# A change to a kernel

A Trainium2 kernel in raw Bass. Each change is traced through the code before it is run; then its result is given, and at the end why.

## The inputs

From the reference program:

~~~python
kernel_name = 'mk_flamingo_gated_d4_seqx_r8_ae5a50'
~~~

The reference program's inputs, by name, type and shape:

~~~text
x: float32 [4, 256, 128]
ctx_1024: float32 [4, 256, 128]
mask_BxS2_ff1: float32 [4, 256]
mask_BxS2_ik0: int32 [4, 256]
g_xattn: float32 [4]
g_ffn: float32 [4]
L0_xattn_Wq: float32 [128, 128]
L0_xattn_bq: float32 [128]
L0_xattn_Wk: float32 [128, 128]
L0_xattn_bk: float32 [128]
L0_xattn_Wv: float32 [128, 128]
L0_xattn_bv: float32 [128]
L0_xattn_Er: float32 [256, 8]
L0_ffn_Wr: float32 [128, 8]
L0_ffn_br: float32 [8]
L0_ffn_W1: float32 [8, 128, 512]
L0_ffn_b1: float32 [8, 512]
L0_ffn_W2: float32 [8, 128, 512]
L0_ffn_b2: float32 [8, 512]
L0_ffn_W3: float32 [8, 512, 128]
L0_ffn_b3: float32 [8, 128]
L1_xattn_Wq: float32 [128, 128]
L1_xattn_bq: float32 [128]
L1_xattn_Wk: float32 [128, 128]
L1_xattn_bk: float32 [128]
L1_xattn_Wv: float32 [128, 128]
L1_xattn_bv: float32 [128]
L1_ffn_clip_x: float32 [1]
L1_ffn_clip_down: float32 [1]
L1_ffn_w_gate: float32 [352, 128]
L1_ffn_w_up: float32 [352, 128]
L1_ffn_w_down: float32 [128, 352]
L2_xattn_WQ: float32 [128, 128]
L2_xattn_WK: float32 [128, 128]
L2_xattn_WV: float32 [128, 128]
L2_xattn_WO: float32 [128, 128]
L2_ffn_W1: float32 [8, 128, 256]
L2_ffn_b1: float32 [8, 256]
L2_ffn_W2: float32 [8, 256, 128]
L2_ffn_b2: float32 [8, 128]
L2_ffn_Wg: float32 [128, 8]
L2_ffn_bg: float32 [8]
L3_xattn_gamma_x: float32 [128]
L3_xattn_beta_x: float32 [128]
L3_xattn_gamma_l: float32 [128]
L3_xattn_beta_l: float32 [128]
L3_xattn_Wq: float32 [128, 512]
L3_xattn_Wkv: float32 [128, 1024]
L3_xattn_Wo: float32 [512, 128]
L3_ffn_gate_w: float32 [128, 8]
L3_ffn_Wu: float32 [8, 128, 32]
L3_ffn_Wv: float32 [8, 128, 32]
L3_ffn_Wo: float32 [8, 32, 128]
~~~

## The kernel

This version passes the check below. Parts that the changes do not touch are left out, as marked.

~~~python
from contextlib import ExitStack
import concourse.bass as bass
import numpy as np
from concourse import mybir
F32 = mybir.dt.float32
BF16 = mybir.dt.bfloat16
F32R = mybir.dt.float32r
U32 = mybir.dt.uint32
I32 = mybir.dt.int32
ALU = mybir.AluOpType
ACT = mybir.ActivationFunctionType
AX = mybir.AxisListType
P = 128
NB, S, D = 4, 256, 128
NT = NB * S // P
TOK = NB * S
NH, DH = 16, 8
NPART = 3
# ... lines 19 to 21 left out
CI, NI = 88, 4
# ... lines 23 to 28 left out
TAKE_AT = {0: (12, 14, 14, 16), 2: (8, 9, 11, 12)}
JOBS = {0: 8, 2: 4}
TURN, WEIGH = 2, 3
WIDE = 96
NB8 = 16 * NH3 * (DH3 + 1) + WIDE - (DH3 + 1)
# ... lines 34 to 44 stand in the diff
UNITS3 = [(2 * b + s, 2 * c + k, 1, 512) for b in range(NB) for c in range(4) for s in range(2) for k in range(2)]
N8, N1, N3 = len(UNITS8), len(UNITS1), len(UNITS3)
BASE = {0: 0, 1: N8, 2: N8 + N1, 3: 2 * N8 + N1}
UNITS = {0: UNITS8, 1: UNITS1, 2: UNITS8, 3: UNITS3}
LAST = {k: [i for i, u in enumerate(v) if i + 1 == len(v) or v[i + 1][0] != u[0]] for k, v in UNITS.items()}
GROUPS = {0: 0, 1: 8, 2: 12, 3: 20}
COPIER = ["V"] * (2 * N8 + N1) + ["AV"[i % 2] for i in range(N3)]
# ... lines 52 to 55 left out
def _plan_misc():
    m = []
    def add(name, n, who):
        m.extend((f"{name}.{i}", who) for i in range(n))
# ... lines 60 to 67 stand in the diff
        if i in EXTRA:
            m.append((EXTRA[i], "V" if EXTRA[i][0] == "v" else "A"))
    add("ln1", 2, "A"); add("router0", 1, "V"); add("cwT0", 2, "A"); add("yT0", 2, "V")
    add("v2", 2, "A"); add("ln2", 2, "A"); add("q1", 2, "A"); add("mean", 2, "A")
    add("wgT", 1, "A"); add("wuT", 1, "A"); add("wdT", 1, "A"); add("wdrow", 1, "A"); add("ln3", 2, "A")
    add("lnc", 2, "A"); add("xmax", 1, "V"); add("hmax", 1, "V")
    add("ln4", 2, "A"); add("q2", 2, "A")
    add("oT2", 2, "A"); add("wo2", 2, "V")
    add("ln5", 2, "A"); add("router2", 1, "V"); add("cwT2", 2, "A"); add("yT2", 2, "V")
    m.extend((f"kc.{c}.{n}", "A") for c in range(4) for n in range(2))
    add("vc", NT, "A")
    add("ln8", 2, "V")
    for c in range(4):
        for n in range(2):
            m.append((f"kl.{c}.{n}", "A")); m.append((f"q3.{c}.{n}", "A"))
    for t in range(NT):
        m.append((f"vl.{t}", "AV"[t % 2]))
    for r in range(ROUNDS3 + TAIL3):
        for behind, names in ((0, "rb.0 rb.1"), (1, "wo3"), (3, "ln9"), (4, "router3 uv.0"), (5, "uv.1"), (8, "sT"),
                              (9, "y3")):
            b = _batch3(r, behind)
            for name in names.split() if b is not None else ():
                name, _, t = name.partition(".")
                m.append((f"{name}.{2 * b + int(t)}" if t else f"{name}.{b}", "A" if name in ("rb", "ln9", "sT") else "V"))
# ... lines 92 to 95 left out
def build(nc, I, out):
    with ExitStack() as ctx:
        def sb(name, shape, dt=F32):
            return ctx.enter_context(nc.sbuf_tensor(name, shape, dt))
        def sem(name):
            return ctx.enter_context(nc.semaphore(name))
        def dram(name, shape, dt):
            return nc.dram_tensor(name, shape, dt, kind="Internal").ap()
# ... lines 104 to 108 left out
        cnT = sb("cnT", [P, TOK])
        arenaA = sb("arenaA", [P, 16384])
        QS = arenaA[0:STACK, 0:8192].bitcast(BF16).rearrange("p (b h t) -> p b h t", b=NB, h=NH)
        KS = arenaA[0:STACK, 8192:16384].bitcast(BF16).rearrange("p (b h t) -> p b h t", b=NB, h=NH)
# ... lines 113 to 120 stand in the diff
            return nc.alloc_sbuf_tensor_at(name, shape, F32R, offset=at)
        wh = place("wh", at_b, [P, 2, 1536])
        wl = place("wl", at_b + 4 * 3072, [P, 2, 1536])
        hh = place("hh", at_b + 4 * 6144, [P, 2, 512])
        hl = place("hl", at_b + 4 * 7168, [P, 2, 512])
        k2f = ctxr[:].rearrange("p t d -> p (t d)")
        k2parts = arenaB[:, 6144:7680].bitcast(BF16).rearrange("p (a t) -> p a t", a=NPART)
        k1f = cnT
        hh_more, hl_more = place("hh_more", at_b + 4 * 512, [P, 2, 512]), place("hl_more", at_b + 4 * 2048, [P, 2, 512])
        h1 = arenaB[:, 0:4096].rearrange("p (c t) -> p c t", c=NI)
        h1q = arenaB[:, 4096:6144].bitcast(BF16).rearrange("p (c t) -> p c t", c=NI)
        VX = arenaB[:, 0:8320].rearrange("p (k h e) -> p k h e", k=16, h=NH3)
# ... lines 133 to 148 left out
        v9 = sb("v9", [P, NT * NH * (DH + 1) + WIDE])
        V9 = v9[:, 0:NT * NH * (DH + 1)].rearrange("p (t h e) -> p t h e", t=NT, h=NH)
        VA = sb("VA", [P, NT, D + 1])
        Sx = sb("Sx", [P, 2, 512])
# ... lines 153 to 158 stand in the diff
        erp = sb("erp", [STACK, NPART, S], BF16)
        erf = sb("erf", [STACK, S])
        ES = sb("ES", [STACK, S], BF16)
        mk2 = sb("mk2", [P, NT])
# ... lines 163 to 197 left out
        def arrives(name, tile, group):
            group = group or name
            if group not in group_sem:
                group_sem[group] = sem("ld_" + group)
# ... lines 202 to 225 left out
        wg = load("wg", [CI, NI, D], group="ffn1"); wu = load("wu", [CI, NI, D], group="ffn1")
        wd = load("wd", [D, NI * CI], group="ffn1")
        lnp = load("lnp", [D, 4], group="layer3small")
        wr3 = load("wr3", [D, E], group="layer3small")
        def load_late(name, at, n):
            return arrives(name, arenaA[:, 12288 + at:12288 + at + n], "layer3")
        wq3, wkv3 = load_late("wq3", 0, 512), load_late("wkv3", 512, 1024)
        wo3 = load_late("wo3", 2048, 512).rearrange("p (c d) -> p c d", c=4)
        wuv = load_late("wuv", 2560, 512)
        wf3 = load_late("wf3", 3072, 256).rearrange("p (c d) -> p c d", c=2)
        ps = ctx.enter_context(nc.psum_tensor("ps", [P, 8, 512], F32))
        SC = [ps[:, 0, :], ps[:, 1, :]]
# ... lines 238 to 244 stand in the diff
        ld_x0, ld_x, ld_ctx, ld_er, ld_mrow = (sem("ld_" + n) for n in ("x0", "x", "ctx", "er", "mrow"))
        ld_ctxT = [sem(f"ld_ctxT{n}") for n in range(2)]
        stats_ready, moments_ready, variance_ready = sem("stats_ready"), sem("moments_ready"), sem("variance_ready")
        rstd_ready, rows_normed, x_updated = sem("rstd_ready"), sem("rows_normed"), sem("x_updated")
        misc_ready, misc_emptied_v, misc_emptied_a = sem("misc_ready"), sem("misc_emptied_v"), sem("misc_emptied_a")
        v_step, g_step = sem("v_step"), sem("g_step")
        nbq_ready, gates_ready = sem("nbq_ready"), sem("gates_ready")
        sig_exp, pool_consts, rinv_ready = sem("sig_exp"), sem("pool_consts"), sem("rinv_ready")
        kparts_ready, qparts_ready = sem("kparts_ready"), sem("qparts_ready")
# ... lines 254 to 261 stand in the diff
        probsT_copied = {"V": sem("probsT_copied_v"), "A": sem("probsT_copied_a")}
        weights_scaled = sem("weights_scaled")
        xmax_ready, hmax_ready, xq_ready = sem("xmax_ready"), sem("hmax_ready"), sem("xq_ready")
        hscale_ready, hclipped = sem("hscale_ready"), sem("hclipped")
        hq_ready0, hq_ready1 = sem("hq_ready0"), sem("hq_ready1")
        l1_gate, l1_silu, l1_up, l1_hidden, l1_down = (sem("l1_" + n) for n in ("gate", "silu", "up", "hidden", "down"))
        router_in, router_exp, cw_ready = sem("router_in"), sem("router_exp"), sem("cw_ready")
        moe = {l: {n: sem(f"moe{l}_{n}") for n in ("gate", "act", "up", "mixed", "hi", "lo", "down", "raw0", "raw1",
                                                   "w_hi", "w_lo", "x_hi", "x_lo", "weighed", "summed")} for l in (0, 2)}
        cw_stored, cw_loaded = sem("cw_stored"), [sem(f"cw_loaded{e}") for e in range(E)]
        rope_in, rope_done, vones = sem("rope_in"), sem("rope_done"), sem("vones")
        swapped = [sem(f"swapped{c}") for c in range(4)]
        heads_ready, pair_hi, pair_lo = sem("heads_ready"), sem("pair_hi"), sem("pair_lo")
        silu3, s3_ready, out_stored = sem("silu3"), sem("s3_ready"), sem("out_stored")
# ... lines 276 to 279 left out
        def emptied(eng, name):
            i = AT[name]
            eng.wait_ge(misc_emptied_v if MISC[i][1] == "V" else misc_emptied_a, EMPTIED[i])
        def filled(eng, name):
            eng.wait_ge(misc_ready, AT[name] + 1)
            return MB[AT[name] % 2]
        def copied(eng, u):
            eng.wait_ge(probsT_copied[COPIER[u]], sum(c == COPIER[u] for c in COPIER[:u + 1]))
        def rows_of(b):
            return slice(S * b, S * b + S)
# ... lines 290 to 296 left out
        def experts_taken(layer, j):
            at, first = TAKE_AT[layer][0:2], TAKE_AT[layer][2:4]
            return [(e, n) for e in range(E) for n in range(2) if j == (JOBS[layer] * e + at[n] if e else first[n])]
# ... lines 300 to 311 left out
        def _(sp):
            def fetch(name, ap):
                sp.dma_start(loads[name][0][:], ap).then_inc(loads[name][1], 16)
            xd, rows = I["x"].rearrange("(t p) d -> p t d", p=P), slice(2, NT)
            sp.dma_start(x[:, 0:2, :], xd[:, 0:2, :]).then_inc(ld_x0, 16)
            fetch("front", I["front"])
            sp.dma_start(x[:, rows, :], xd[:, rows, :]).then_inc(ld_x, 16)
            sp.dma_start(ctxT[:, 0:512], I["ctxT"][:, 0:512]).then_inc(ld_ctxT[0], 16)
            sp.dma_start(erf[:], I["er72"]).then_inc(ld_er, 16)
            sp.dma_start(ctxT[:, 512:1024], I["ctxT"][:, 512:1024]).then_inc(ld_ctxT[1], 16)
# ... lines 322 to 324 left out
            def store_queries(n, b):
                sp.wait_ge(qparts_ready, NPART * (NB * n + b + 1))
                sp.dma_start(qpd[n, b].rearrange("a d h t -> (d h) a t"), qparts[:, :, rows_of(b)]) \
                    .then_inc(qp_stored[b], 16)
            def store_keys(n, b):
                sp.wait_ge(kparts_ready, 2 * n + b // 2 + 1)
                for a in range(NPART):
                    sp.dma_start(kpd[n, b, :, a], (k2parts if n else kparts)[:, a, rows_of(b)]) \
                        .then_inc(kp_stored[b], 16)
            def stack_queries(n, b):
                sp.wait_ge(qp_stored[b], 16 * (n + 1))
                src = bass.AP(qpd.tensor, qpd[n, b].offset, [[NH * S, NPART * DH], [0, NPART], [1, NH * S]])
                sp.dma_start(QS[:, b].rearrange("p h t -> p (h t)"), src).then_inc(qs_loaded[b], 16)
            def stack_keys(n, b):
                sp.wait_ge(kp_stored[b], 16 * NPART * (n + 1))
                for a in range(NPART):
                    src = bass.AP(kpd.tensor, kpd[n, b].offset, [[NH * S, NPART * DH], [1, NH * S]])
                    sp.dma_start(KS[NPART * DH * a:NPART * DH * (a + 1), b].rearrange("p h t -> p (h t)"), src) \
                        .then_inc(ks_loaded[b], 16)
            def experts(layer, e):
                m, s = moe[layer], e % 2
                if e >= 2:
                    sp.wait_ge(m["w_lo"], PIECES[layer] * (e - 1))
                if layer == 0:
                    sp.dma_start(ring[:, s, 0:512], I["f1"][e]).then_inc(m[f"raw{s}"], 16)
                    sp.dma_start(ring[:, s, 512:1024], I["f2"][e]).then_inc(m[f"raw{s}"], 16)
                    sp.dma_start(ring[:, s, 1024:1536].rearrange("p (c d) -> p c d", c=4),
                                 I["f3"][e].rearrange("(c p) d -> p c d", p=P)).then_inc(m[f"raw{s}"], 16)
                else:
                    sp.dma_start(ring[:, s, 0:256], I["g1"][e]).then_inc(m[f"raw{s}"], 16)
                    sp.dma_start(ring[:, s, 256:512].rearrange("p (c d) -> p c d", c=2),
                                 I["g2"][e].rearrange("(c p) d -> p c d", p=P)).then_inc(m[f"raw{s}"], 16)
            def store_coefficients(i, layer):
                emptied(sp, f"cwT{layer}.1")
                sp.dma_start(cwd[i], cwT[:]).then_inc(cw_stored, 16)
                sp.wait_ge(cw_stored, 16 * (i + 1))
            def spread_coefficients(i, e):
                if e < E:
                    sp.dma_start(cwB[:, e, :], cwd[i, e].partition_broadcast(P)).then_inc(cw_loaded[e], 16)
# ... lines 364 to 406 stand in the diff
                fetch(n, I[n])
            for n in ("br0", "br2"):
                fetch(n, I[n].partition_broadcast(P))
            experts(0, 1)
            for b in range(NB):
                store_keys(1, b)
            for n in ("wq1", "wq2", "wv2", "wo2", "maski", "wr2", "gb1", "gb2"):
                fetch(n, I[n])
            sp.dma_start(ctxr[:], I["ctx"].rearrange("(t p) d -> p t d", p=P)).then_inc(ld_ctx, 16)
# ... lines 416 to 418 left out
            sp.wait_ge(scores_ready, N8)
            for b in range(NB):
                stack_keys(1, b)
# ... lines 422 to 427 left out
            sp.wait_ge(moe[0]["up"], JOBS[0] * E)
            sp.dma_start(closed, I["mrow"].partition_broadcast(P)).then_inc(ld_mrow, 16)
            for b in range(NB + 1):
                if b < NB:
                    store_queries(1, b)
                if b >= 1:
                    stack_queries(1, b - 1)
            experts(2, 0)
            experts(2, 1)
            sp.wait_ge(scores_ready, BASE[3])
# ... lines 438 to 448 left out
            for c in range(4):
                emptied(sp, f"kc.{c}.1")
                for p in range(0, P, HALF):
                    q = p + HALF if p % DH3 == 0 else p - HALF
                    sp.dma_start(k_swapped(c)[p:p + HALF], KT3[q:q + HALF, c, :, 0:S]).then_inc(swapped[c], 16)
            for b in range(NB):
                emptied(sp, f"y3.{b}")
                sp.dma_start(out[rows_of(b), :].rearrange("(t p) d -> p t d", p=P), x[:, 2 * b:2 * b + 2, :]) \
                    .then_inc(out_stored, 16)
            sp.wait_ge(out_stored, 16 * NB)
        @block.gpsimd
        def _(pool):
# ... lines 461 to 473 left out
            def rsqrt(n):
                for f in range(2):
                    s = slice(4 * f, 4 * f + 4)
                    pool.wait_ge(variance_ready, variance_step(n, f))
                    nc.gpsimd.tensor_tensor(rstd[:, s], veps[:, s], mhalf[:, s], ALU.pow).then_inc(rstd_ready, 1)
            def split_keys(name, i, part):
                k, parts = (k2f, k2parts) if name == "k2" else (kf, kparts)
                s = slice(512 * (i % 2), 512 * (i % 2) + 512)
                pool.wait_ge(keys_rounded, 2 * i + 1 + part)
                if part == 0:
                    emptied(pool, f"{name}.{i % 2}")
                    nc.gpsimd.tensor_tensor(k[:, s], k[:, s], parts[:, 0, s], ALU.subtract).then_inc(keys_left, 1)
                else:
                    nc.gpsimd.tensor_tensor(parts[:, 2, s], k[:, s], parts[:, 1, s], ALU.subtract).then_inc(kparts_ready, 1)
            pool.wait_ge(pool_consts, 1)
            for b in range(NB):
                c = slice(2 * b, 2 * b + 2)
                pool.wait_ge(variance_ready, b + 1)
                nc.gpsimd.tensor_tensor(rstd[:, c], veps[:, c], mhalf[:, c], ALU.pow).then_inc(rstd_ready, 1)
# ... lines 493 to 502 stand in the diff
            def split_piece(layer, e, k):
                m, s, a = moe[layer], e % 2, PIECE * k
                pool.wait_ge(m["w_hi"], PIECES[layer] * e + k + 1)
                nc.gpsimd.tensor_tensor(wl[:, s, a:a + PIECE], ring[:, s, a:a + PIECE],
# ... lines 507 to 513 left out
            def add_expert(layer, e, n):
                m, half = moe[layer], xnT[:, 512 * n:512 * n + 512]
                pool.wait_ge(m["weighed"], 2 * (e - 1) + n + 1)
                pool.wait_ge(m["summed"], 2 * (e - 1) + n + 1)
                nc.gpsimd.tensor_tensor(half, half, Sx[:, n, :], ALU.add).then_inc(m["summed"], 1)
            pool.wait_ge(pool_consts, 8)
            exponentials(0)
            for k in range(PIECES[0]):
                split_piece(0, 1, k)
            for e in range(E):
# ... lines 524 to 530 stand in the diff
            for n in (3, 4, 5, 6):
                rsqrt(n)
            m = moe[2]
            for k in range(PIECES[2]):
                split_piece(2, 0, k)
# ... lines 536 to 546 left out
            nc.gpsimd.memset(arenaB[:, 16 * NH3 * (DH3 + 1):], 0.0).then_inc(vones, 1)
# ... lines 548 to 553 left out
            def root(b):
                c = slice(2 * b, 2 * b + 2)
                pool.wait_ge(variance_ready, variance_step(9, 0) + b)
                nc.gpsimd.tensor_tensor(rstd[:, c], veps[:, c], mhalf[:, c], ALU.pow).then_inc(rstd_ready, 1)
            def expert_rows(t):
                b, s = t // 2, rows_of(t % 2)
                pool.wait_ge(cw_ready, 2 + b + 1)
                if b >= 1:
                    filled(pool, f"sT.{b - 1}")
                emptied(pool, f"uv.{t}")
# ... lines 564 to 580 left out
        def _(act):
            def take(name, dst, func=ACT.Copy, **kw):
                bank = filled(act, name)
                nc.scalar.activation(dst, bank, func, **kw).then_inc(misc_emptied_a, 1)
            def load_table(func):
                nc.scalar.activation(small[:, 60:61], ones[:, 0:1], func)
            def halves(name, dst, func=ACT.Copy, **kw):
# ... lines 588 to 596 stand in the diff
                act.wait_ge(min_ready, u + 1)
                if u >= 2:
                    act.wait_ge(probsT_ready, u - 1)
                for k in range(g):
# ... lines 601 to 603 left out
            def copy_probs(layer, i):
                u = BASE[layer] + i
                if COPIER[u] == "A":
# ... lines 607 to 609 left out
                    nc.scalar.activation(PT[:, u % 2, :], TP[u % 2], ACT.Copy).then_inc(probsT_copied["A"], 1)
            def round_chunk(g):
                if g >= 2:
                    act.wait_ge(scores_ready, BASE[3] + 4 * (g - 1))
                for hi, _, raw in chunk(g):
                    nc.scalar.activation(hi, raw, ACT.Copy).then_inc(pair_hi, 1)
            def latent_exps(u):
                i = u - BASE[3]
                b, j = i // 16, i % 4 // 2 * NH3 + i % 16 // 4 * 2 + i % 2
                act.wait_ge(min_ready, u + 1)
# ... lines 620 to 624 left out
            def latent_copy(u):
                act.wait_ge(probsT_ready, u + 1)
                act.wait_ge(pv_done, u - 3)
                nc.scalar.activation(turned_probs(u), TP[u % 2], ACT.Copy).then_inc(probsT_copied["A"], 1)
            def finished_batch(r):
                b = _batch3(r, 0)
                if b is not None:
                    if b >= 1:
                        act.wait_ge(s3_ready, 2 * b)
                    for s in range(2):
                        take(f"rb.{2 * b + s}", spread[:, s, :])
                b = _batch3(r, 8)
                if b is not None:
                    if b >= 1:
                        filled(act, f"y3.{b - 1}")
                    take(f"sT.{b}", Sx[:, 1, :])
                b = _batch3(r, 4)
                if b is not None:
                    bank = filled(act, f"ln9.{b}")
                    nc.scalar.activation(xnT[:, rows_of(b)], bank[:, 0:S], ACT.Copy).then_inc(misc_emptied_a, 1)
                for k in range(2):
                    b = _batch3(r, 5 + k)
                    if b is not None:
                        act.wait_ge(out_read, GROUPS[3] + b + 1)
                        bank = filled(act, f"uv.{2 * b + k}")
# ... lines 650 to 652 left out
                if b is not None:
                    act.wait_ge(router_in, 2 + b + 1)
                    c = slice(2 * b, 2 * b + 2)
# ... lines 656 to 667 left out
            def first_turned(b):
                bank = filled(act, f"ln0.{b}")
                nc.scalar.activation(xnT[:, rows_of(b)], bank[:, 0:S], ACT.Copy).then_inc(misc_emptied_a, 1)
            def first_queries(b):
                bank = filled(act, f"q0.{b}")
                nc.scalar.activation(qf[:, rows_of(b)], bank[:, 0:S], ACT.Identity, bias=nbq0, scale=-SLICE8) \
                    .then_inc(misc_emptied_a, 1)
            def other_keys(i):
# ... lines 676 to 688 left out
                if name in ("k1.0", "k1.1"):
                    n = int(name[-1])
                    loaded(act, "b1")
                    take(name, k1f[:, 512 * n:512 * n + 512], ACT.Identity, bias=b1[:, 1:2])
            def attention(layer):
                for i in range(len(UNITS[layer]) + WEIGH + 2):
                    if layer == 0 and i + LEAD < N8:
                        rel(i + LEAD)
# ... lines 697 to 702 left out
            def round_piece(layer, e, k):
# ... lines 704 to 710 left out
                nc.scalar.activation(wh[:, s, a:a + PIECE], ring[:, s, a:a + PIECE], ACT.Copy).then_inc(m["w_hi"], 1)
            def next_piece(layer, j):
                e, k = j // JOBS[layer], j % JOBS[layer]
                if e + 1 < E and k in PIECE_AT[layer]:
                    round_piece(layer, e + 1, PIECE_AT[layer].index(k))
            def round_rows(layer):
                emptied(act, f"ln{5 if layer else 1}.1")
                nc.scalar.activation(xh[:], xnT[:], ACT.Copy).then_inc(moe[layer]["x_hi"], 1)
            def take_coefficients(layer, j):
                n = j - COEF_AT[layer] - 1
                if n in (0, 1):
                    bank = filled(act, f"cwT{layer}.{n}")
                    nc.scalar.activation(cwT[:, 512 * n:512 * n + 512], bank[0:E, :], ACT.Copy).then_inc(misc_emptied_a, 1)
            def experts0():
                m = moe[0]
                for j in range(E * 8 + 1):
                    if j < E * 8:
# ... lines 728 to 731 left out
                        nc.scalar.activation(sg[:, j % 2, :], SC[j % 2], ACT.Silu, bias=hb1[:, e, c:c + 1]) \
# ... lines 733 to 736 left out
                    if j >= 1:
# ... lines 738 to 740 left out
                        nc.scalar.activation(hh[:, (j - 1) % 2, :], PR[:, (j - 1) % 2, :], ACT.Copy) \
# ... lines 742 to 744 left out
            def experts2():
                m = moe[2]
                for j in range(E * 4 + 1):
# ... lines 748 to 754 left out
                    if j >= 1:
                        hi, _, rows = hidden2(j - 1)
# ... lines 757 to 759 left out
                        nc.scalar.activation(hi, rows, ACT.Copy).then_inc(m["hi"], 1)
                    take_coefficients(2, j)
                    next_piece(2, j)
            def keys(name, k, parts, i, **kw):
                s = slice(512 * (i % 2), 512 * (i % 2) + 512)
                bank = filled(act, f"{name}.{i % 2}")
                nc.scalar.activation(parts[:, 0, s], bank, ACT.Identity, **kw).then_inc(keys_rounded, 1)
                nc.scalar.activation(k[:, s], bank, ACT.Identity, **kw).then_inc(misc_emptied_a, 1)
            def keys_part1(k, parts, i):
                s = slice(512 * (i % 2), 512 * (i % 2) + 512)
# ... lines 770 to 774 left out
            first_turned(0)
            act.wait_ge(nbq_ready, 1)
            first_queries(0)
            keys("k0", kf, kparts, 0, bias=b0[:, 1:2])
# ... lines 779 to 791 stand in the diff
                round_piece(0, 0, k)
            halves("ln1", xnT)
            round_rows(0)
            loaded(act, "hb1")
            experts0()
            for n in range(2):
                bank = filled(act, f"v2.{n}")
                for k in range(4):
                    ins = nc.scalar.activation(V9[:, 4 * n + k, :, 0:DH],
                                               bank[:, 128 * k:128 * k + 128].rearrange("p (h e) -> p h e", h=NH),
                                               ACT.Copy)
                ins.then_inc(misc_emptied_a, 1)
# ... lines 804 to 808 left out
            for n in range(2):
                bank = filled(act, f"mean.{n}")
                nc.scalar.activation(mean[:, 2 * n:2 * n + 2, :, :],
                                     bank[:, 0:2 * 144].rearrange("p (b h e) -> p b h e", b=2, h=NH), ACT.Copy,
                                     scale=1.0 / S).then_inc(misc_emptied_a, 1)
            for name, dst in (("wgT.0", wgT), ("wuT.0", wuT)):
                bank = filled(act, name)
                nc.scalar.activation(dst[:], bank[:, 0:NI * CI], ACT.Copy).then_inc(misc_emptied_a, 1)
            bank = filled(act, "wdT.0")
            nc.scalar.activation(wdT[:], bank[0:CI, :].rearrange("p (c d) -> p c d", c=NI), ACT.Copy) \
                .then_inc(misc_emptied_a, 1)
            bank = filled(act, "wdrow.0")
            nc.scalar.activation(wdrow[:], bank[:, 0:D], ACT.Copy).then_inc(misc_emptied_a, 1)
# ... lines 822 to 825 left out
            for j in range(2 * NI):
# ... lines 827 to 831 left out
                nc.scalar.activation(sg[0:CI, j % 2, :], SC[j % 2][0:CI, :], ACT.Silu,
# ... lines 833 to 848 left out
            for c in range(4):
                for n in range(2):
                    bank = filled(act, f"kc.{c}.{n}")
                    nc.scalar.activation(KT3[:, c, 2 * n:2 * n + 2, 0:S], bank.rearrange("p (b t) -> p b t", b=2),
                                         ACT.Copy).then_inc(misc_emptied_a, 1)
            act.wait_ge(vones, 2)
            def values(kind):
                for t in range(0, NT, 1 if kind == "vc" else 2):
                    k = 4 * (t // 2) + 2 * (kind == "vl") + t % 2
                    bank = filled(act, f"{kind}.{t}")
                    nc.scalar.activation(VX[:, k, :, 0:DH3], bank.rearrange("p (h e) -> p h e", h=NH3),
                                         ACT.Copy).then_inc(misc_emptied_a, 1)
            values("vc")
            for c in range(4):
                for n in range(2):
                    bank = filled(act, f"kl.{c}.{n}")
                    nc.scalar.activation(KT3[:, c, 2 * n:2 * n + 2, S:2 * S], bank.rearrange("p (b t) -> p b t", b=2),
                                         ACT.Copy).then_inc(misc_emptied_a, 1)
                    take(f"q3.{c}.{n}", QT3[:, c, 512 * n:512 * n + 512], scale=-float(DH3) ** -0.5)
# ... lines 868 to 870 left out
            emptied(act, "q3.3.1")
# ... lines 872 to 874 left out
        def _(dve):
# ... lines 876 to 880 left out
            def moments(n, src, tiles, k=None):
                for t in tiles:
                    if k is not None and k > 0:
                        dve.wait_ge(x_updated, NT * (k - 1) + t + 1)
                    nc.vector.bn_stats(st[:, t, :], src[:, t, :]).then_inc(stats_ready, 1)
# ... lines 886 to 892 left out
            def norm_rows(n, src, k=None, dst=None):
                for f in range(2):
                    moments(n, src, range(4 * f, 4 * f + 4), k)
                for t in range(NT):
                    if t % 4 == 0:
                        dve.wait_ge(rstd_ready, variance_step(n, t // 4))
                    nc.vector.tensor_scalar((dst or xn)[:, t, :], src[:, t, :], mv[:, t, 0:1], rstd[:, t:t + 1],
# ... lines 900 to 918 left out
            def everywhere(dst, src, name, ready):
                emptied(dve, "wdrow.0")
                nc.vector.tensor_scalar(diag[:], ident[:], src, None, ALU.mult).then_inc(ready, 1)
                bank = filled(dve, name)
                nc.vector.tensor_reduce(dst, bank[:, 0:P], AX.X, ALU.max).then_inc(misc_emptied_v, 1)
                emptied(dve, name)
            def take_rows(name, dst, add):
                bank = filled(dve, name)
                v = bank.rearrange("p (t e) -> p t e", t=4)
                nc.vector.tensor_tensor(dst, v, add, ALU.add).then_inc(misc_emptied_v, 1)
            def values8(name, bias, halves=(0, 1)):
                for n in halves:
                    bank = filled(dve, f"{name}.{n}")
                    for k in range(4):
                        dst = V9[:, 4 * n + k, :, 0:DH]
                        v = bank[:, 128 * k:128 * k + 128].rearrange("p (h e) -> p h e", h=NH)
                        if bias is None:
                            ins = nc.vector.tensor_copy(dst, v)
                        else:
                            ins = nc.vector.tensor_tensor(dst, v, bias[:].rearrange("p (h e) -> p h e", h=NH), ALU.add)
                    ins.then_inc(misc_emptied_v, 1)
            def split_queries(name, b, per=1):
# ... lines 941 to 943 left out
                emptied(dve, f"{name}.{b // per}")
# ... lines 945 to 952 left out
            def minima(layer, i):
                t, _, g, w = UNITS[layer][i]
                u = BASE[layer] + i
                dve.wait_ge(scores_ready, u + 1)
                if u >= 2:
                    dve.wait_ge(probs_ready, u - 1)
                if layer == 0:
# ... lines 960 to 966 stand in the diff
                        Sx[:, u % 2, k * w:(k + 1) * w], SC[u % 2][:, k * w:(k + 1) * w], added,
                        1.0, 3e38, ALU.add, ALU.min,
                        smin[:, u % 2, k:k + 1])
                ins.then_inc(min_ready, 1)
            def copy_probs(layer, i):
                u = BASE[layer] + i
                if COPIER[u] == "V":
# ... lines 974 to 976 left out
                    nc.vector.tensor_copy(PT[:, u % 2, :], TP[u % 2]).then_inc(probsT_copied["V"], 1)
            def finish(layer, k):
# ... lines 979 to 981 left out
                if layer in (0, 2):
# ... lines 983 to 992 left out
                    else:
                        m = mean[:, k // 2, :, 0:DH]
                        yv = y.rearrange("p (h e) -> p h e", h=NH)
                        d = sg[:, 1, 0:D]
# ... lines 997 to 999 left out
                elif layer == 1:
# ... lines 1001 to 1008 left out
            def other_values(i):
                if EXTRA.get(i - 2) in ("q0.2", "q0.3"):
                    split_queries("q0", int(EXTRA[i - 2][-1]))
                if EXTRA.get(i - 1) == "v0.1":
                    values8("v0", bv0, (1,))
# ... lines 1014 to 1017 left out
            def attention(layer):
                n = len(UNITS[layer])
                for i in range(n + WEIGH + 2):
# ... lines 1021 to 1026 left out
                    if i - WEIGH in LAST[layer]:
                        finish(layer, LAST[layer].index(i - WEIGH))
            def latent_minimum(u):
                dve.wait_ge(scores_ready, u + 1)
                dve.wait_ge(probs_ready, u - 1)
                nc.vector.tensor_reduce(smin[:, u % 2, 0:1], SC[u % 2], AX.X, ALU.min).then_inc(min_ready, 1)
            def latent_copy(u):
                dve.wait_ge(probsT_ready, u + 1)
                dve.wait_ge(pv_done, u - 3)
                nc.vector.tensor_copy(turned_probs(u), TP[u % 2]).then_inc(probsT_copied["V"], 1)
            def finished_batch(r):
                b = _batch3(r, -1)
                if b is not None:
                    dve.wait_ge(probs_ready, BASE[3] + 16 * (b + 1))
                    if b >= 1:
                        filled(dve, f"rb.{2 * b - 1}")
                    nc.vector.reciprocal(rinv3[:, b % 2, :], sums3[:, b % 2, :]).then_inc(rinv_ready, 1)
                b = _batch3(r, 0)
                if b is not None:
                    dve.wait_ge(pv_done, BASE[3] + 16 * (b + 1))
                    if b >= 1:
                        filled(dve, f"wo3.{b - 1}")
                    for s in range(2):
                        emptied(dve, f"rb.{2 * b + s}")
                        ins = nc.vector.tensor_tensor(sg[:, s, :], OB[s], spread[:, s, :], ALU.mult)
                    ins.then_inc(out_read, 1)
                b = _batch3(r, 2)
                if b is not None:
                    rows = x[:, 2 * b:2 * b + 2, :].rearrange("p t d -> p (t d)")
                    nc.vector.scalar_tensor_tensor(rows, filled(dve, f"wo3.{b}")[:, 0:S], tg[:, 3:4], rows,
                                                   ALU.mult, ALU.add).then_inc(misc_emptied_v, 1)
                    emptied(dve, f"wo3.{b}")
# ... lines 1059 to 1067 left out
                if b is not None:
                    rows = x[:, 2 * b:2 * b + 2, :].rearrange("p t d -> p (t d)")
                    nc.vector.scalar_tensor_tensor(rows, filled(dve, f"y3.{b}")[:, 0:S], tg[:, 7:8], rows,
# ... lines 1071 to 1087 left out
            def latent_router(b):
                c = slice(2 * b, 2 * b + 2)
                bank = filled(dve, f"router3.{b}")
                nc.vector.tensor_copy(lg[:, c, :], bank[:, 0:2 * E].rearrange("p (t e) -> p t e", t=2)) \
                    .then_inc(misc_emptied_v, 1)
                emptied(dve, f"router3.{b}")
# ... lines 1094 to 1104 left out
            def latent_gate(t):
                b, s = t // 2, rows_of(t % 2)
                bank = filled(dve, f"uv.{t}")
# ... lines 1108 to 1114 left out
            def latent_coefficients(b):
                c = slice(2 * b, 2 * b + 2)
# ... lines 1117 to 1132 left out
            def choose_experts(n, name, bias):
                bank = filled(dve, name)
# ... lines 1135 to 1146 left out
            def index_experts(n, half):
                for t in range(4 * half, 4 * half + 4):
                    ins = nc.vector.max_index(lix[:, t, :], lmx[:, t, :], lg[:, t, :])
                link(ins)
                if half == 1:
# ... lines 1152 to 1171 left out
            def route(layer, name, bias, j):
# ... lines 1173 to 1175 left out
                step = ROUTE_AT[layer].index(j)
# ... lines 1177 to 1201 left out
            def experts0():
                m = moe[0]
                for j in range(E * 8 + 9):
                    if j < E * 8:
# ... lines 1206 to 1211 left out
                        nc.vector.scalar_tensor_tensor(PR[:, j % 2, :], TP[j % 2], hb2[:, e, c:c + 1], sg[:, j % 2, :],
# ... lines 1213 to 1224 left out
            def experts2():
                m = moe[2]
                for j in range(E * 4 + 9):
                    if 1 <= j <= E * 4:
                        hi, lo, rows = hidden2(j - 1)
# ... lines 1230 to 1232 left out
                        nc.vector.tensor_tensor(lo, rows, hi.bitcast(F32), ALU.subtract).then_inc(m["lo"], 1)
                    route(2, "router2.0", br2, j)
                    weigh_expert(2, j)
            def add_half(name, n, gate):
                rows = x[:, 4 * n:4 * n + 4, :].rearrange("p t d -> p (t d)")
                nc.vector.scalar_tensor_tensor(rows, filled(dve, name), tg[:, gate:gate + 1], rows, ALU.mult, ALU.add) \
# ... lines 1239 to 1335 left out
            for j in range(2 * NI):
# ... lines 1337 to 1339 left out
                nc.vector.scalar_tensor_tensor(h1[0:CI, c, 512 * n:512 * n + 512], TP[j % 2][0:CI, :], fu[:, c:c + 1],
                                               sg[0:CI, j % 2, :], ALU.mult, ALU.mult).then_inc(l1_hidden, 1)
# ... lines 1342 to 1359 left out
            for n in range(2):
# ... lines 1361 to 1364 left out
                rows = x[:, 4 * n:4 * n + 4, :]
                nc.vector.scalar_tensor_tensor(rows, y, fac, rows, ALU.mult, ALU.add).then_inc(x_updated, 4)
# ... lines 1367 to 1404 left out
        def _(pe):
# ... lines 1406 to 1418 left out
            def rows(name, xT, w):
# ... lines 1420 to 1444 left out
            def rel(r):
                t, h, g, w = UNITS8[r]
                if h == 0 and t % 2 == 0:
                    pe.wait_ge(qs_loaded[t // 2], 16)
                bank = room(f"qer.{r}")
                for k in range(g):
                    ins = nc.tensor.matmul(bank[:, k * w:(k + 1) * w], QS[:, t // 2, h + k, t % 2 * P:t % 2 * P + P],
                                           ES[:, S - w:S], start=True, stop=True)
                ins.then_inc(misc_ready, 1)
            def scores(layer, i):
# ... lines 1455 to 1460 left out
                if u >= 2:
                    pe.wait_ge(min_ready, u - 1)
# ... lines 1463 to 1467 left out
                elif layer == 1:
# ... lines 1469 to 1480 left out
            def weigh(layer, i):
# ... lines 1482 to 1489 left out
                for k in range(4):
# ... lines 1491 to 1496 left out
                    elif layer == 1:
# ... lines 1498 to 1501 left out
            def attention(layer):
                n = len(UNITS[layer])
                for i in range(n + WEIGH + 2):
                    if layer == 0 and i + LEAD < N8:
                        rel(i + LEAD)
# ... lines 1507 to 1514 left out
            def latent_scores(r):
                g, s = r // 2, r % 2
                (k_hi, k_lo, _), (q_hi, q_lo, _) = chunk(g)
                rows, q = (slice(0, DH3), slice(DH3, P)), slice(P * s, P * s + P)
                pe.wait_ge(pair_lo, 2 * g + 2)
                for step, (lhs, rhs) in enumerate(((q_hi, k_hi), (q_hi, k_lo), (q_lo, k_hi))):
                    for k in range(2):
# ... lines 1522 to 1524 left out
                        ins = nc.tensor.matmul(SC[u % 2], lhs[rows[k], q], rhs[rows[k], :],
# ... lines 1526 to 1553 left out
            def finished_batch(r):
                b = _batch3(r, 1)
                if b is not None:
                    bank = room(f"wo3.{b}")
                    pe.wait_ge(out_read, GROUPS[3] + b + 1)
                    for s in range(2):
                        for c in range(4):
                            ins = nc.tensor.matmul(bank[:, P * s:P * s + P], sg[:, s, P * c:P * c + P], wo3[:, c, :],
# ... lines 1562 to 1571 left out
                if b is not None:
                    bank = room(f"router3.{b}")
                    emptied(pe, f"ln9.{b}")
# ... lines 1575 to 1594 left out
                if b is not None:
                    bank = room(f"y3.{b}")
                    emptied(pe, f"sT.{b}")
# ... lines 1598 to 1629 left out
            def three(out, w, at, xs_hi, xs_lo, start, stop):
                nc.tensor.matmul(out, wh[:, w, at:at + P], xs_hi, start=start, stop=False)
                nc.tensor.matmul(out, wh[:, w, at:at + P], xs_lo, start=False, stop=False)
                return nc.tensor.matmul(out, wl[:, w, at:at + P], xs_hi, start=False, stop=stop)
            def experts(layer, nch, b):
# ... lines 1635 to 1637 left out
                for j in range(nj + 3):
# ... lines 1639 to 1652 left out
                    if j >= 3:
# ... lines 1654 to 1663 left out
                        if i % per == 0 and e == (1 if layer == 0 else 2):
                            emptied(pe, f"cwT{layer}.1")
# ... lines 1666 to 1698 left out
            def first_queries(b):
                bank = room(f"q0.{b}")
                emptied(pe, f"ln0.{b}")
                nc.tensor.matmul(bank[:, 0:S], wq0, xnT[:, rows_of(b)], start=True, stop=True).then_inc(misc_ready, 1)
            def other_projection(i):
# ... lines 1704 to 1706 left out
                elif name == "q0":
                    first_queries(n)
                elif name == "k0":
                    keys_half("k0", wk0, n)
                else:
                    w = {"k2": wk2, "k1": wk1, "v1": wv1, "v0": wv0}[name]
# ... lines 1713 to 1717 left out
            first_turned(0)
            first_queries(0)
            keys_half("k0", wk0, 0)
            first_turned(1)
# ... lines 1722 to 1733 stand in the diff
            turn_rows(1, "ln1", between=3, behind=4)
            turned("ln1")
            loaded(pe, "wr0", "hb3")
            logits("router0.0", wr0)
            experts(0, 4, hb3)
            loaded(pe, "wv2", "wq1")
            rows("v2", ctxT, wv2[:])
# ... lines 1741 to 1744 left out
            for n in range(2):
                emptied(pe, f"q1.{n}")
# ... lines 1747 to 1755 left out
            for name, w, k in (("wgT.0", wg, 1), ("wuT.0", wu, 2)):
# ... lines 1757 to 1763 left out
            for c in range(NI):
                ins = nc.tensor.transpose(bank[0:CI, P * c:P * c + P], wd[:, CI * c:CI * c + CI], ident[:])
# ... lines 1766 to 1812 left out
            rows("wo2", xnT, wo2[:])
# ... lines 1814 to 1830 left out
            for n in range(2):
                emptied(pe, f"ln8.{n}")
# ... lines 1833 to 1847 left out
            for n in ("q3.3.1", "vl.6", "vl.7"):
                emptied(pe, n)
            latent_attention()
def _constants():
    half = DH3 // 2
# ... lines 1853 to 1863 left out
def _lay_out(a):
# ... lines 1865 to 1868 left out
    lay = {
# ... lines 1870 to 1889 left out
        "wg": g["L1_ffn_w_gate"].reshape(NI, CI, D).transpose(1, 0, 2),
        "wu": g["L1_ffn_w_up"].reshape(NI, CI, D).transpose(1, 0, 2), "wd": g["L1_ffn_w_down"],
# ... lines 1892 to 1911 left out
~~~

## The check

Each version is built for the chip and then run in the instruction-level simulator with its race detector on. The run must end, and the outputs must be finite and agree with the reference within bounds. A version can fail by a data race, a semaphore race, a deadlock, NaN or inf, wrong values, a read of memory that it has not written, or a refusal by the build. The simulator fills memory that was never written with NaN and refuses most reads of bytes that still belong to an earlier tile.

## Change 1, to the kernel above

~~~diff
--- before.py
+++ after.py
@@ -34,11 +34,11 @@
 BIG = 1e30
 ROUND = 1.5 * 2.0 ** 23
 QMAX = 127.0
-LEAD, LAG = 7, 2
+LEAD = 8
 EXTRA = {1: "ln0.2", 3: "q0.2", 4: "k0.1", 6: "ln0.3", 8: "q0.3", 9: "v0.1", 13: "k2.0", 19: "k2.1", 23: "k1.0", 25: "k1.1",
          28: "v1.0", 31: "v1.1"}
 LEFT_AT = {7: ("k0", 1, 0), 11: ("k0", 1, 1), 16: ("k2", 2, 0), 20: ("k2", 2, 1), 22: ("k2", 3, 0), 26: ("k2", 3, 1)}
-STAGE, SKEW = 4, 8
+STAGE, SKEW, ROWS = 6, 8, 64
 SLICE8 = float(DH) ** -0.5
 UNITS8 = [(t, h, (4, 2)[t % 2], (128, 256)[t % 2]) for t in range(NT) for h in range(0, NH, (4, 2)[t % 2])]
 UNITS1 = [(2 * b, 0, 2, 256) for b in range(NB)]
@@ -60,8 +60,8 @@
     def first(b):
         m.extend(((f"ln0.{b}", "A"), (f"q0.{b}", "A")))
     first(0); m.append(("k0.0", "A")); first(1)
-    add("qer", STAGE + 1, "A")
-    m.extend((("v0.0", "V"), ("qer.5", "A"), ("qer.6", "A")))
+    add("qer", 5, "A")
+    m.extend((("v0.0", "V"), ("qer.5", "A"), ("qer.6", "A"), ("qer.7", "A")))
     for i in range(N8):
         if i + LEAD < N8:
             m.append((f"qer.{i + LEAD}", "A"))
@@ -113,8 +113,8 @@
         KT3 = arenaA[:, 0:8192].rearrange("p (c b k) -> p c b k", c=4, b=NB)
         QT3 = arenaA[:, 8192:8192 + 4096].rearrange("p (c t) -> p c t", c=4)
         arenaB = sb("arenaB", [P, NB8])
-        stage = arenaB[:, 0:STAGE * 512].rearrange("p (n w) -> p n w", n=STAGE)
-        skewed = arenaB[:, STAGE * 512:(STAGE + SKEW) * 512].rearrange("p (n w) -> p n w", n=SKEW)
+        stage4 = arenaB[:, 0:4 * 512].rearrange("p (n w) -> p n w", n=4)
+        skewed = arenaB[:, 4 * 512:(4 + SKEW) * 512].rearrange("p (n w) -> p n w", n=SKEW)
         cwB = arenaA[:, 0:8192].rearrange("p (e t) -> p e t", e=E)
         at_b = nc.sbuf_base - NB8 * 4
         def place(name, at, shape):
@@ -153,6 +153,7 @@
         PR = sb("PR", [P, 2, 512])
         PT = sb("PT", [P, 2, 512])
         sg = sb("sg", [P, 2, 512])
+        stages = (stage4[:, 0:2, :], stage4[:, 2:4, :], sg)
         sums3, rinv3 = sb("sums3", [P, 2, 2 * NH3]), sb("rinv3", [P, 2, 2 * NH3])
         xq = sb("xq", [P, TOK], BF16)
         ones = sb("ones", [P, P])
@@ -238,7 +239,7 @@
         TP = [ps[:, 2, :], ps[:, 3, :]]
         OB = [ps[:, 4, :], ps[:, 5, :]]
         MB = [ps[:, 6, :], ps[:, 7, :]]
-        relpos = dram("relpos", (N8, P, 512), F32)
+        relpos = dram("relpos", (N8 // 2, 2, 2, ROWS, 512), F32)
         qpd = dram("qpd", (2, NB, NPART, DH, NH, S), BF16)
         kpd = dram("kpd", (2, NB, DH, NPART, NH, S), BF16)
         cwd = dram("cwd", (2, E, TOK), F32)
@@ -254,8 +255,8 @@
         keys_rounded, keys_left, es_ready = sem("keys_rounded"), sem("keys_left"), sem("es_ready")
         kp_stored, qp_stored, ks_loaded, qs_loaded = ([sem(f"{n}{b}") for b in range(NB)] for n in
                                                       ("kp_stored", "qp_stored", "ks_loaded", "qs_loaded"))
-        rel_stored = [sem(f"rel_stored{i}") for i in range(STAGE)]
-        rel_loaded = [sem(f"rel_loaded{i}") for i in range(SKEW)]
+        rel_stored = [sem(f"rel_stored{i}") for i in range(STAGE // 2)]
+        rel_loaded = [sem(f"rel_loaded{i}") for i in range(SKEW // 2)]
         rel_masked = sem("rel_masked")
         scores_ready, min_ready, probs_ready = sem("scores_ready"), sem("min_ready"), sem("probs_ready")
         probsT_ready, pv_done, out_read = sem("probsT_ready"), sem("pv_done"), sem("out_read")
@@ -364,43 +365,47 @@
             store_queries(0, 0)
             stack_queries(0, 0)
             store_keys(0, 0)
-            def store_rel(r):
-                emptied(sp, f"qer.{r}")
-                sp.dma_start(relpos[r], stage[:, r % STAGE, :]).then_inc(rel_stored[r % STAGE], 16)
-            def load_rel(r):
-                w = UNITS8[r][3]
-                sp.wait_ge(rel_stored[r % STAGE], 16 * (r // STAGE + 1))
-                if r >= SKEW:
-                    sp.wait_ge(min_ready, r - SKEW + 1)
-                src = bass.AP(relpos.tensor, relpos[r].offset + P - 1, [[512 - 1, P], [w, 512 // w], [1, w]])
-                sp.dma_start(skewed[:, r % SKEW, :].rearrange("p (g w) -> p g w", w=w), src) \
-                    .then_inc(rel_loaded[r % SKEW], 16)
-            for r in range(N8 + LAG):
-                if r < N8:
-                    store_rel(r)
-                if r == 1:
+            def halves_of(q):
+                g, w = UNITS8[2 * q][2:]
+                return ((0, g, g * (w - ROWS)), (1, g, g * w))
+            def store_rel(q, half, g, n):
+                rows, to = slice(ROWS * half, ROWS * half + ROWS), relpos[q, half]
+                dst = bass.AP(relpos.tensor, to.offset, [[n, ROWS], [ROWS * n, 2], [1, n]])
+                sp.dma_start(dst, stages[q % 3][rows, :, 512 - n:512]).then_inc(rel_stored[q % 3], 16)
+            def load_rel(q, half, g, n):
+                rows, at = slice(ROWS * half, ROWS * half + ROWS), 2 * q % SKEW
+                src = bass.AP(relpos.tensor, relpos[q, half].offset + (ROWS - 1) * g, [[n - g, ROWS], [ROWS * n, 2], [1, n]])
+                sp.dma_start(skewed[rows, at:at + 2, 0:n], src).then_inc(rel_loaded[q % (SKEW // 2)], 16)
+            for q in range(N8 // 2 + 1):
+                if q < N8 // 2:
+                    emptied(sp, f"qer.{2 * q + 1}")
+                    for half in halves_of(q):
+                        store_rel(q, *half)
+                if q == 0:
                     stack_keys(0, 0)
-                if 1 <= r <= STAGE:
-                    load_rel(r - 1)
-                elif r >= STAGE + LAG:
-                    load_rel(r - LAG)
-                if r in (3, 13, 18):
-                    store_queries(0, (3, 13, 18).index(r) + 1)
-                if r in (6, 16, 20):
-                    stack_queries(0, (6, 16, 20).index(r) + 1)
-                if r in (4, 21, 22):
-                    store_keys(0, (4, 21, 22).index(r) + 1)
-                if r in (8, 24, 27):
-                    stack_keys(0, (8, 24, 27).index(r) + 1)
-                if r == 12:
+                if q >= 1:
+                    sp.wait_ge(rel_stored[(q - 1) % 3], 32 * ((q - 1) // 3 + 1))
+                    if q > SKEW // 2:
+                        sp.wait_ge(min_ready, 2 * q - SKEW)
+                    for half in halves_of(q - 1):
+                        load_rel(q - 1, *half)
+                if q in (1, 7, 9):
+                    store_queries(0, (1, 7, 9).index(q) + 1)
+                if q in (3, 8, 10):
+                    stack_queries(0, (3, 8, 10).index(q) + 1)
+                if q in (2, 11, 12):
+                    store_keys(0, (2, 11, 12).index(q) + 1)
+                if q in (4, 12, 14):
+                    stack_keys(0, (4, 12, 14).index(q) + 1)
+                if q == 6:
                     for n in ("wk2", "wk1", "wv1"):
                         fetch(n, I[n])
-                if r == 23:
+                if q == 13:
                     for n in ("b1", "maskf"):
                         fetch(n, I[n])
                     fetch("bv1", I["bv1"].partition_broadcast(P))
-                if r in (29, 30, 31):
-                    for n in (("wg",), ("wu",), ("wd",))[r - 29]:
+                if q in (15, 16, 17):
+                    for n in (("wg",), ("wu",), ("wd",))[q - 15]:
                         fetch(n, I[n])
             experts(0, 0)
             for n in ("iota", "wr0", "hb1", "hb2", "hb3"):
@@ -493,10 +498,10 @@
             for part in range(2):
                 split_keys("k0", 0, part)
             for r in range(N8):
-                w = UNITS8[r][3]
-                pool.wait_ge(rel_loaded[r % SKEW], 16 * (r // SKEW + 1))
-                v = skewed[:, r % SKEW, :].rearrange("p (g w) -> p g w", w=w)[:, :, w - P:w]
-                nc.gpsimd.affine_select(out=v, in_=v, pattern=[[0, 512 // w], [-1, P]], compare_op=ALU.is_ge,
+                g = UNITS8[r][2]
+                pool.wait_ge(rel_loaded[r // 2 % (SKEW // 2)], 32 * (r // SKEW + 1))
+                v = skewed[:, r % SKEW, 512 - g * P:512].rearrange("p (c g) -> p c g", g=g)
+                nc.gpsimd.affine_select(out=v, in_=v, pattern=[[-1, P], [0, g]], compare_op=ALU.is_ge,
                                         fill=BIG, base=0, channel_multiplier=1).then_inc(rel_masked, 1)
                 if r in LEFT_AT:
                     split_keys(*LEFT_AT[r])
@@ -524,7 +529,7 @@
                 if e + 2 < E:
                     for k in range(PIECES[0]):
                         split_piece(0, e + 2, k)
-                        if e == 5 and k == 1:
+                        if e == 5 and k == 3:
                             rsqrt(2)
                 for n in range(2 if 0 < e < E - 1 else 0):
                     add_expert(0, e, n)
@@ -588,9 +593,12 @@
                 for n in range(2):
                     take(f"{name}.{n}", dst[:, 512 * n:512 * n + 512], func, **kw)
             def rel(r):
-                if r >= STAGE:
-                    act.wait_ge(rel_stored[r % STAGE], 16 * (r // STAGE))
-                take(f"qer.{r}", stage[:, r % STAGE, :])
+                q, g = r // 2, UNITS8[r][2]
+                if q >= 3:
+                    act.wait_ge(rel_stored[q % 3], 32 * (q // 3))
+                bank = filled(act, f"qer.{r}")
+                nc.scalar.activation(stages[q % 3][:, r % 2, :].rearrange("p (c g) -> p c g", g=g),
+                                     bank.rearrange("p (g c) -> p c g", g=g), ACT.Copy).then_inc(misc_emptied_a, 1)
             def exps(layer, i):
                 _, _, g, w = UNITS[layer][i]
                 u = BASE[layer] + i
@@ -779,13 +787,14 @@
             first_turned(1)
             first_queries(1)
             keys_part1(kf, kparts, 0)
-            for r in range(STAGE + 1):
+            for r in range(5):
                 rel(r)
             loaded(act, "gates", "clips")
             nc.scalar.activation(tg[:], gates[:], ACT.Tanh).then_inc(gates_ready, 1)
             nc.scalar.activation(sg2, clips[:], ACT.Exp, scale=-1.0).then_inc(sig_exp, 1)
             rel(5)
             rel(6)
+            rel(7)
             act.wait_ge(pool_consts, 7)
             attention(0)
             for k in range(PIECES[0]):
@@ -960,7 +969,7 @@
                     dve.wait_ge(rel_masked, i + 1)
                 for k in range(g):
                     if layer == 0:
-                        added = skewed[:, i % SKEW, k * w:(k + 1) * w]
+                        added = skewed[:, i % SKEW, :].rearrange("p (c g) -> p g c", g=g)[:, k, :]
                     else:
                         added = closed[:, i * S:(i + 1) * S] if layer == 1 else maskf[:, S - w:S]
                     ins = nc.vector.tensor_tensor_reduce(
@@ -1722,12 +1731,13 @@
             first_queries(1)
             keep_busy(8, SC[0])
             pe.wait_ge(es_ready, 1)
-            for r in range(STAGE + 1):
+            for r in range(5):
                 rel(r)
             loaded(pe, "wv0")
             value_rows("v0", wv0[:], 0)
             rel(5)
             rel(6)
+            rel(7)
             pe.wait_ge(pool_consts, 7)
             attention(0)
             keep_busy(18, SC[0])
~~~

### Trace

1. The hunks in the diff's order.
 - Constants: `LEAD` 7 to 8, `LAG` removed, `STAGE` 6, `ROWS` 64.
 - `_plan_misc`: five `qer`, `v0.0`, then `qer.5` to `qer.7`.
 - `arenaB`: `stage4` takes columns 0 to 2047, `skewed` 2048 to 6143.
 - `stages`: two halves of `stage4`, plus `sg`.
 - `relpos`: (24, 2, 2, 64, 512).
 - Semaphores: three `rel_stored`, four `rel_loaded`.
 - SP loop: unit pairs `q`, stored and loaded by row half; other transfers renumbered.
 - Pool: mask over (c g); `rsqrt(2)` moves to `k == 3`.
 - ACT: `rel` writes interleaved columns, plus `rel(7)`.
 - DVE: `added` is a stride-g view. PE: `rel(7)`.

2. Unit counts. Even `t` gives 4 units with g=4, w=128; odd `t` gives 8 with g=2, w=256. N8 = 4·12 = 48, so q runs 0 to 23. Runs of 4 and 8 are even, so both units of a pair share t, g and w, as `UNITS8[2 * q][2:]` assumes.

3. Is the store right? ACT puts bank column k·w+c at stage column c·g+k; both views are [128, w, g]. For half 0, n = g(w−64) = 512−64g: 256 for g=4, 384 for g=2. The source `stages[q % 3][rows, :, 512 - n:512]` is [64, 2, n], and the destination has dims 64, 2, n. The furthest element is 63n + 64n + n − 1 = 128n − 1, at most 65535, inside `relpos[q, half]`. It packs densely, and each source column was written by ACT.

4. Is the skew right? Unit row i must receive column (j+127−i)g+k. In half 1, with i'=i−64, the load index is i'·n+(63−i')g+x, which is stored column (j+63−i')g+k = (j+127−i)g+k. In half 0 the stored origin is column 64g, giving 64g+(j+63−i)g+k, the same. Spill into the next row happens in half 0 when j ≥ w−127+i, and in half 1 when j+127−i ≥ w, the same bound. The last row i'=63 has shift 0 and ends at its own row's end, so nothing unwritten in DRAM is read.

5. Does the mask cover the spill? `v` takes the last 128 columns c = j−(w−128), and keeps i−c ≥ 0. Spill means c ≥ i+1, filled with BIG. The pattern `[[-1, P], [0, g]]` matches the shape (128, g). DVE's `"p (c g) -> p g c"` then reads column c·g+k for head k, length w. Values agree.

6. Half 0 loads only `skewed[rows, at:at+2, 0:n]`, so rows 0 to 63 lack columns n to 511. Who wrote those? On the first use of slots 0 to 3 no printed line does; they would be NaN unless a left-out constant setup wrote them. Pool's `affine_select` names them as input. They have j ≥ w−64, so c ≥ 64 > i for every row below 64. All of them become BIG before DVE reads, since DVE waits `rel_masked, i + 1`. On later trips the columns hold older data, ordered through the same chain. NaN is selected away, not computed with; whether the bare input read alone is refused cannot be read from the code. This stays a risk.

7. Store counts. Each q adds 32 to `rel_stored[q % 3]`. SP waits 32·((q−1)//3+1) before loading q−1: q=1 waits 32, q=4 waits 64 on semaphore 0, q=24 waits 256 on semaphore 2. ACT at q=3 waits 32 on semaphore 0 before reusing the buffer, and at q=23 waits 224 on semaphore 2. Could the two DMAs on one semaphore mislead? The Trainium skill warns that DMAs in flight on one semaphore can fill each other's count, but every wait here is for the full sum of both. Store q+3 cannot be issued until ACT refills the buffer after that full wait.

8. Load counts. Pair q adds 32 to `rel_loaded[q % 4]`; Pool waits 32·(r//8+1) at index r//2%4. r=0 and 1 wait 32 on index 0, r=8 waits 64, r=47 waits 192 on index 3. At iteration q the load fills slots last used by units 2q−10 and 2q−9; `min_ready, 2 * q - SKEW` means unit 2q−9 is done. For q=5 it waits 2, covering units 0 and 1. DVE's minimum follows Pool's mask of both, so the semaphore is ordered too.

9. Is `sg` free during layer 0? Printed users are layer 2's `d = sg[:, 1, 0:D]`, layer 1's Silu, `experts0` and layer 3. ACT's Silu in `experts0` comes after exps(47), which needs min_ready 48, then rel_masked 48, rel_loaded, and the store of q=23. That orders the last DMA read of `sg`. Lines inside `finish` are left out, so its `y` is not checked.

10. Misc order. PE and ACT both run rel 0 to 4, then 5, 6, 7, then rel(i+8), as the plan lists them; DVE's `v0.0` sits after `qer.4`. ACT's rel(6) and rel(7) need store 0, which needs `qer.1` emptied.

11. Can the pair order hang? DVE unit i needs load i//2, issued at SP iteration i//2+1 after `qer` at most i+3 is emptied; ACT has done up to i+8 by step i. ACT rel(i+8) needs store (i+2)/2, which needs `qer` i+3. PE rel(12) at step 4 needs stack_queries(0,1), at SP q=3, needing `qer.7`: taken in the prologue. rel(24) at step 16 needs q=8, needing `qer.17` (step 9); its store at q=7 needs split q0.2 at DVE step 5. rel(36) at step 28 needs q=10, `qer.21` (step 13). Keys for units 12, 24, 36 are stacked at q=4, 12, 14, needing `qer.9`, `qer.25`, `qer.29` (steps 1, 17, 21). No cycle.

12. Pool's `rsqrt(2)` at `k == 3` needs PIECES[0] above 3 and must not hold DVE before ACT rounds that piece. The definition of PIECES and the rows that use this root are left out, so no finding rests there.

13. Arena reuse. `wh` overlays `stage4` and part of `skewed`, and `round_piece(0, 0, k)` follows ACT's attention, whose last exps waited on the final minimum. All stores and loads precede that by step 9's chain.

14. Forecast: indices, counts and orders close. The riskiest access is `affine_select` over columns that half 0 never loads; `compare_op=ALU.is_ge, fill=BIG` discards each of them. A lesser risk is the unseen placement of `rsqrt(2)`. A pass is the likelier result.

Verdict before the run: it passes the check (chance of passing: 68 in 100).

### Result

The version read memory that it had not written, or went out of bounds.

~~~text
RuntimeError: Attempt to read data for sbuf tensor arenaB (id: 13) accessed memory that's partially uninitialized
~~~

## Trying a fix

Step 6 found this: the message's uninitialized `arenaB` holds `skewed`, whose rows 0 to 63 lack columns `n` onward. Slots 4 to 7 also lack 384 to 511. A repair must write the tails before Pool's mask reads them; one early Pool memset covers all eight slots.

~~~diff
--- before.py
+++ after.py
@@ -258,5 +258,5 @@
         rel_stored = [sem(f"rel_stored{i}") for i in range(STAGE // 2)]
         rel_loaded = [sem(f"rel_loaded{i}") for i in range(SKEW // 2)]
-        rel_masked = sem("rel_masked")
+        rel_masked, rel_filled = sem("rel_masked"), sem("rel_filled")
         scores_ready, min_ready, probs_ready = sem("scores_ready"), sem("min_ready"), sem("probs_ready")
         probsT_ready, pv_done, out_read = sem("probsT_ready"), sem("pv_done"), sem("out_read")
@@ -383,4 +383,5 @@
                         store_rel(q, *half)
                 if q == 0:
+                    sp.wait_ge(rel_filled, 1)
                     stack_keys(0, 0)
                 if q >= 1:
@@ -491,4 +492,5 @@
                 else:
                     nc.gpsimd.tensor_tensor(parts[:, 2, s], k[:, s], parts[:, 1, s], ALU.subtract).then_inc(kparts_ready, 1)
+            nc.gpsimd.memset(skewed[0:ROWS, :, 256:512], 0.0).then_inc(rel_filled, 1)
             pool.wait_ge(pool_consts, 1)
             for b in range(NB):
~~~

Every column that the first loads omit lies in 256 to 511, so the mask finds it written. SP waits for the memset before its first load, and Pool's mask waits for that load, which orders all three. The patch adds one semaphore where the change removed five, and no space. Remaining risks are the left-out placement around `rsqrt(2)`, a left-out use of `sg`, and a later fault that the early stop hid. Chance of passing: 80 in 100.

The patched version passed the check.

The run confirms that writing the tails first satisfies the check; the patched version was not run on a chip. The masked values are unchanged: `affine_select` replaces every element of the missing tails by `BIG` with or without the memset, so the patch makes the read legal under the check and alters no result. The wait under `if q == 0:` comes earlier than the overlap of writes requires: the loads of pairs 0 and 1 are disjoint from the memset. The half-0 loads of pairs 2 and 3 are not, since they write columns 256 to 383 of slots 4 to 7, which the memset also writes, so those loads must be ordered after the memset. "must write the tails before Pool's mask reads them" is too strong: a mask that skips them, with `BIG` written there, would also do.

## Why change 1 failed

The deciding rule is the check's own: the input operand of `affine_select` must be written, even where the result discards it. Before the change, each load filled all 128 rows by 512 columns of its slot, so `in_=v` met no gap. By the code's predicate, c ≥ 64 > i in the missing tails, so a chip would likewise discard stale bytes there; this is not run.

The trace in hindsight. Step 6 found the columns, then let them go: "whether the bare input read alone is refused cannot be read from the code." The check, printed beside the kernel, settles that: it lists "a read of memory that it has not written" as a failure by itself, and `in_=v` names those bytes as an operand. Step 6 also named only slots 0 to 3, while the first use of slots 4 to 7 has the gap too.

Comparing `0:n` with `512 - g * P:512` decides the case: for g=4, 0:256 against 0:512; for g=2, 0:384 against 256:512. Step 14 then let `fill=BIG` close an access whose problem is the read, not the value.

Steps 3, 4, 5, 7 and 8 hold on recount: the half-0 widths 256 and 384, the skew and mask bounds, the waits 256, 224 and 192, and `min_ready` at 2q − 8. Step 12's doubt about `rsqrt(2)` named no second fault, and the patched version passed with that hunk as it stood.

To carry over. When a change narrows a load into a buffer, compare all rows and columns written to it by then with the full input operand of each instruction that reads it, on the first use of every slot; a mask that discards the missing elements does not make the read legal under this check.
